# Routed-expert block loop: the down projection moved to plain fp32 with a ten-entry weight ring, and its weight, hidden-state and semaphore plumbing reworked

A Trainium2 kernel in raw Bass, reviewed for correctness before it was run.

## The reference

~~~python
import numpy as np
import jax
import jax.numpy as jnp
def _softmax(x, axis=-1):
    return jax.nn.softmax(x, axis=axis)
def _gelu(x):
    return jax.nn.gelu(x, approximate=True)
def _silu(x):
    return jax.nn.silu(x)
def _sigmoid(x):
    return jax.nn.sigmoid(x)
def _layernorm(x, axis=-1, eps=1e-05):
    m = jnp.mean(x, axis=axis, keepdims=True)
    v = jnp.var(x, axis=axis, keepdims=True)
    return (x - m) / jnp.sqrt(v + eps)
def _scatter_add(tgt, idx, src, axis=0):
    return tgt.at[idx].add(src)
def _segment_sum(src, seg, n):
    return jax.ops.segment_sum(src, seg, n)
kernel_name = 'mk_flamingo_gated_d1_seqx_r8_895510'
def setup_inputs(seed: int=0):
    np.random.seed(seed)
    _w = jnp.asarray
    def _rec_inputs():
        import jax
        import jax.numpy as jnp
        _rk = jax.random.key(seed)
        x = -0.0002928 + 1 * jax.random.normal(jax.random.fold_in(_rk, 1), (32, 64, 256), jnp.float32)
        _lenS = 64 - jax.random.randint(jax.random.fold_in(_rk, 7), (32,), 0, max(1, 64 // 4) + 1, jnp.int32)
        _lenS2 = 64 - jax.random.randint(jax.random.fold_in(_rk, 8), (32,), 0, max(1, 64 // 4) + 1, jnp.int32)
        _ctx_2048P = jax.random.normal(jax.random.fold_in(_rk, 11), (32, 16, 256), jnp.float32)
        _ctx_2048c = jax.random.dirichlet(jax.random.fold_in(_rk, 511), 0.3 * jnp.ones((16,), jnp.float32), (32, 64))
        _ctx_2048t = jnp.einsum('bsk,bkd->bsd', _ctx_2048c, _ctx_2048P)
        _ctx_2048t = _ctx_2048t * jax.lax.rsqrt(jnp.mean(jnp.square(_ctx_2048t)) + 1e-12) * 0.953939
        ctx_2048 = -1.39393e-06 + 0.999914 * (_ctx_2048t + 0.3 * jax.random.normal(jax.random.fold_in(_rk, 611), (32, 64, 256), jnp.float32))
        _g = jax.random.normal(jax.random.fold_in(_rk, 9001), (2, 1), jnp.float32)
        _g = jnp.sign(_g) * jnp.maximum(jnp.abs(_g), 1.0) + (_g == 0) * 1.0
        g_xattn = _g[0]
        g_ffn = _g[1]
        return (x, ctx_2048, g_xattn, g_ffn)
    x, ctx_2048, g_xattn, g_ffn = _rec_inputs()
    def _L0_xattn_setup():
        import jax, jax.numpy as jnp
        import numpy as np
        B, S, E, NH = (2, 128, 256, 16)
        DH = E // NH
        EPS = 1e-06
        def _mlstm_forward(q, k, v, Wi, bi, Wf, bf, ln_scale):
            b, s, e = q.shape
            nh = Wi.shape[1]
            dh = e // nh
            x = jnp.concatenate([q, k, v], axis=-1)
            ig = (x @ Wi + bi).transpose(0, 2, 1)[..., None]
            fg = (x @ Wf + bf).transpose(0, 2, 1)[..., None]
            split = lambda t: t.reshape(b, s, nh, dh).transpose(0, 2, 1, 3)
            qh, kh, vh = (split(q), split(k), split(v))
            log_f = jax.nn.log_sigmoid(fg)
            log_f_cum = jnp.concatenate([jnp.zeros((b, nh, 1, 1), q.dtype), jnp.cumsum(log_f, axis=2)], axis=2)
            fg_mat = log_f_cum - jnp.transpose(log_f_cum, (0, 1, 3, 2))
            ltr = jnp.tril(jnp.ones((s, s), dtype=bool))
            log_fg = jnp.where(ltr, fg_mat[:, :, 1:, 1:], -jnp.inf)
            log_D = log_fg + jnp.transpose(ig, (0, 1, 3, 2))
            max_log_D = jnp.max(log_D, axis=-1, keepdims=True)
            D = jnp.exp(log_D - max_log_D)
            qk = jnp.einsum('bhsd,bhtd->bhst', qh, kh) / jnp.sqrt(jnp.asarray(dh, q.dtype))
            C = qk * D
            normalizer = jnp.maximum(jnp.abs(C.sum(-1, keepdims=True)), jnp.exp(-max_log_D))
            Cn = C / (normalizer + EPS)
            h = jnp.einsum('bhst,bhtd->bhsd', Cn, vh)
            mu = h.mean(-1, keepdims=True)
            var = ((h - mu) ** 2).mean(-1, keepdims=True)
            hn = (h - mu) * jax.lax.rsqrt(var + EPS)
            hn = hn * ln_scale.reshape(1, nh, 1, dh)
            return hn.transpose(0, 2, 1, 3).reshape(b, s, e)
        key = jax.random.key(seed)
        ks = jax.random.split(key, 6)
        q = jax.random.normal(ks[0], (B, S, E), dtype=jnp.float32)
        k = jax.random.normal(ks[1], (B, S, E), dtype=jnp.float32)
        v = jax.random.normal(ks[2], (B, S, E), dtype=jnp.float32)
        Wi = jax.random.normal(ks[3], (3 * E, NH), dtype=jnp.float32) * 0.02
        bi = jax.random.normal(ks[4], (NH,), dtype=jnp.float32) * 0.1
        Wf = jax.random.normal(ks[5], (3 * E, NH), dtype=jnp.float32) * 0.02
        bf = jnp.linspace(3.0, 6.0, NH, dtype=jnp.float32)
        ln_scale = jnp.ones((E,), dtype=jnp.float32)
        return {'q': q, 'k': k, 'v': v, 'Wi': Wi, 'bi': bi, 'Wf': Wf, 'bf': bf, 'ln_scale': ln_scale}
    _L0_xattn_all = _L0_xattn_setup()
    _L0_xattn_in = {k: v for k, v in _L0_xattn_all.items() if k in ('Wi', 'bi', 'Wf', 'bf', 'ln_scale')}
    del _L0_xattn_all
    def _L0_ffn_setup():
        import jax, jax.numpy as jnp
        import numpy as np
        TOP_K = 4
        key = jax.random.key(seed)
        ks = jax.random.split(key, 8)
        B, S, H = (1, 128, 256)
        E, I = (60, 176)
        I_SH = 704
        s = 0.02
        return {'hidden_states': jax.random.normal(ks[0], (B, S, H), jnp.float32), 'gate_w': jax.random.normal(ks[1], (E, H), jnp.float32) * s, 'shared_gate_w': jax.random.normal(ks[2], (1, H), jnp.float32) * s, 'w13': jax.random.normal(ks[3], (E, 2 * I, H), jnp.float32) * s, 'w2': jax.random.normal(ks[4], (E, H, I), jnp.float32) * s, 'se_gate_up_w': jax.random.normal(ks[5], (2 * I_SH, H), jnp.float32) * s, 'se_down_w': jax.random.normal(ks[6], (H, I_SH), jnp.float32) * s}
    _L0_ffn_all = _L0_ffn_setup()
    _L0_ffn_in = {k: v for k, v in _L0_ffn_all.items() if k in ('gate_w', 'shared_gate_w', 'w13', 'w2', 'se_gate_up_w', 'se_down_w')}
    del _L0_ffn_all
    return {'x': x, 'ctx_2048': ctx_2048, 'g_xattn': g_xattn, 'g_ffn': g_ffn, 'L0_xattn_Wi': _L0_xattn_in['Wi'], 'L0_xattn_bi': _L0_xattn_in['bi'], 'L0_xattn_Wf': _L0_xattn_in['Wf'], 'L0_xattn_bf': _L0_xattn_in['bf'], 'L0_xattn_ln_scale': _L0_xattn_in['ln_scale'], 'L0_ffn_gate_w': _L0_ffn_in['gate_w'], 'L0_ffn_shared_gate_w': _L0_ffn_in['shared_gate_w'], 'L0_ffn_w13': _L0_ffn_in['w13'], 'L0_ffn_w2': _L0_ffn_in['w2'], 'L0_ffn_se_gate_up_w': _L0_ffn_in['se_gate_up_w'], 'L0_ffn_se_down_w': _L0_ffn_in['se_down_w']}
def reference(x, ctx_2048, g_xattn, g_ffn, L0_xattn_Wi, L0_xattn_bi, L0_xattn_Wf, L0_xattn_bf, L0_xattn_ln_scale, L0_ffn_gate_w, L0_ffn_shared_gate_w, L0_ffn_w13, L0_ffn_w2, L0_ffn_se_gate_up_w, L0_ffn_se_down_w):
    import jax
    import jax.numpy as jnp
    def _L0_xattn_ref(q, k, v, Wi, bi, Wf, bf, ln_scale):
        import jax, jax.numpy as jnp
        import numpy as np
        B, S, E, NH = (2, 128, 256, 16)
        DH = E // NH
        EPS = 1e-06
        def _mlstm_forward(q, k, v, Wi, bi, Wf, bf, ln_scale):
            b, s, e = q.shape
            nh = Wi.shape[1]
            dh = e // nh
            x = jnp.concatenate([q, k, v], axis=-1)
            ig = (x @ Wi + bi).transpose(0, 2, 1)[..., None]
            fg = (x @ Wf + bf).transpose(0, 2, 1)[..., None]
            split = lambda t: t.reshape(b, s, nh, dh).transpose(0, 2, 1, 3)
            qh, kh, vh = (split(q), split(k), split(v))
            log_f = jax.nn.log_sigmoid(fg)
            log_f_cum = jnp.concatenate([jnp.zeros((b, nh, 1, 1), q.dtype), jnp.cumsum(log_f, axis=2)], axis=2)
            fg_mat = log_f_cum - jnp.transpose(log_f_cum, (0, 1, 3, 2))
            ltr = jnp.tril(jnp.ones((s, s), dtype=bool))
            log_fg = jnp.where(ltr, fg_mat[:, :, 1:, 1:], -jnp.inf)
            log_D = log_fg + jnp.transpose(ig, (0, 1, 3, 2))
            max_log_D = jnp.max(log_D, axis=-1, keepdims=True)
            D = jnp.exp(log_D - max_log_D)
            qk = jnp.einsum('bhsd,bhtd->bhst', qh, kh) / jnp.sqrt(jnp.asarray(dh, q.dtype))
            C = qk * D
            normalizer = jnp.maximum(jnp.abs(C.sum(-1, keepdims=True)), jnp.exp(-max_log_D))
            Cn = C / (normalizer + EPS)
            h = jnp.einsum('bhst,bhtd->bhsd', Cn, vh)
            mu = h.mean(-1, keepdims=True)
            var = ((h - mu) ** 2).mean(-1, keepdims=True)
            hn = (h - mu) * jax.lax.rsqrt(var + EPS)
            hn = hn * ln_scale.reshape(1, nh, 1, dh)
            return hn.transpose(0, 2, 1, 3).reshape(b, s, e)
        return _mlstm_forward(q, k, v, Wi, bi, Wf, bf, ln_scale)
    def _L0_ffn_ref(hidden_states, gate_w, shared_gate_w, w13, w2, se_gate_up_w, se_down_w):
        import jax, jax.numpy as jnp
        import numpy as np
        TOP_K = 4
        orig_shape = hidden_states.shape
        E, H = gate_w.shape
        I = w2.shape[2]
        x = hidden_states.reshape(-1, H)
        M = x.shape[0]
        gu = x @ se_gate_up_w.T
        I_sh = se_down_w.shape[1]
        shared = jax.nn.silu(gu[:, :I_sh]) * gu[:, I_sh:] @ se_down_w.T
        shared = shared * jax.nn.sigmoid(x @ shared_gate_w.T)
        logits = x @ gate_w.T
        probs = jax.nn.softmax(logits.astype(jnp.float32), axis=-1)
        weights, sel = jax.lax.top_k(probs, TOP_K)
        cw = jnp.zeros((M, E), jnp.float32).at[jnp.arange(M)[:, None], sel].add(weights)
        def step(acc, ews):
            w13_e, w2_e, cw_e = ews
            gu_e = x @ w13_e.T
            h = jax.nn.silu(gu_e[:, :I]) * gu_e[:, I:]
            return (acc + cw_e[:, None] * (h @ w2_e.T), None)
        sparse, _ = jax.lax.scan(step, jnp.zeros((M, H), jnp.float32), (w13, w2, cw.T))
        return (shared + sparse).reshape(orig_shape)
    x = x + jnp.tanh(g_xattn[0]) * _L0_xattn_ref(_layernorm(x, axis=-1), ctx_2048, ctx_2048, L0_xattn_Wi, L0_xattn_bi, L0_xattn_Wf, L0_xattn_bf, L0_xattn_ln_scale)
    x = x + jnp.tanh(g_ffn[0]) * _L0_ffn_ref(_layernorm(x, axis=-1), L0_ffn_gate_w, L0_ffn_shared_gate_w, L0_ffn_w13, L0_ffn_w2, L0_ffn_se_gate_up_w, L0_ffn_se_down_w)
    return x
_drawn_inputs = setup_inputs
def setup_inputs(seed=0):
    import zlib
    import numpy as np
    out = dict(_drawn_inputs(seed))
    spreads = {'L0_xattn_ln_scale': (1.0, 0.2)}
    factors = {'L0_xattn_bi': 64.0,
     'L0_xattn_Wf': 4.55,
     'L0_ffn_gate_w': 8.0,
     'L0_ffn_shared_gate_w': 8.0,
     'L0_ffn_w13': 8.0,
     'L0_ffn_w2': 8.0,
     'L0_ffn_se_gate_up_w': 6.647,
     'L0_ffn_se_down_w': 6.644}
    for name, (base, spread) in spreads.items():
        noise = np.random.default_rng([zlib.crc32(name.encode()), seed]).standard_normal(out[name].shape)
        drawn = base * np.exp(spread * noise) if base else spread * noise
        out[name] = jnp.asarray(drawn.astype(out[name].dtype))
    for name, factor in factors.items():
        out[name] = (out[name] * factor).astype(out[name].dtype)
    return out
~~~

## The kernel before

This version passed the check below.

Parts that the change does not touch are left out, as marked.

~~~python
import concourse.bass as bass
from concourse import mybir
from contextlib import ExitStack
class SharedSems:
    def __init__(self, sem):
        self.xs_in = [sem(f"xs_in{p}") for p in range(2)]
        self.sgu_done = sem("sgu_done")
        self.ssg_ready = sem("ssg_ready")
        self.sh_ready = sem("sh_ready")
        self.shT_done = sem("shT_done")
        self.shT_ready = sem("shT_ready")
        self.sy_done = sem("sy_done")
        self.sy_out = sem("sy_out")
def flamingo_layer(nc, x, ctx, w_i, b_i, w_f, b_f, ln_scale, g_x, g_f,
                   router_w, w13, w2, se_w13, se_w2, consts, out):
    fp32, fp32r, bf16, i32, u32 = (
        mybir.dt.float32, mybir.dt.float32r, mybir.dt.bfloat16, mybir.dt.int32, mybir.dt.uint32)
    ALU, ACT, AX = mybir.AluOpType, mybir.ActivationFunctionType, mybir.AxisListType
    P = 128
    N, E = x.shape
    S = 64
    T = N // P
    NH = w_i.shape[1]
    DH = E // NH
    KC = E // P
    TG = P // NH
    G = T // TG
    NG = 2 * NH
    VW = DH + 1
    PAD = S // 2
    CT = 4
    DEPTH = 2
    NEG = -3.0e38
    NR = router_w.shape[1]
    NE = NR - 1
    K4 = 4
    I2 = w13.shape[1] // KC
    I = I2 // 2
    IH = I // 2
    SUB = se_w13.shape[0] // P
    WB = 4
    NB = (N * K4 - NE) // P + NE
# ... lines 43 to 47 left out
    g_dram = nc.dram_tensor("g_dram", (2 * T * NH, S), fp32).ap()
    slot_x = nc.dram_tensor("slot_x", (NB * P, E), fp32).ap()
    slot_y = nc.dram_tensor("slot_y", (NB * P, E), fp32).ap()
    with ExitStack() as stack:
        def sb(name, shape, dt=fp32, scope=stack):
            return scope.enter_context(nc.sbuf_tensor(name, shape, dt))
        def sem(name):
            return stack.enter_context(nc.semaphore(name))
        bank = stack.enter_context(nc.psum_tensor("bank", [P, 8, 512], fp32))
# ... lines 57 to 61 left out
        HC = P // DH
# ... lines 63 to 92 left out
        VB = NH // 2 * 2 * 2 * VW
# ... lines 94 to 97 left out
        NZ = 31
        ZW = NB * E // NZ
# ... lines 100 to 120 left out
        EP = 32
# ... lines 122 to 125 left out
        PACK, KIND = NE, NE * NE
# ... lines 127 to 140 left out
        TA, TB, TC = 4, 6, 6
# ... lines 142 to 155 left out
        def after(eng, step_sem, ins):
            steps[step_sem.name] = steps.get(step_sem.name, 0) + 1
            ins.then_inc(step_sem, 1)
            eng.wait_ge(step_sem, steps[step_sem.name])
        def paired(eng, step, first=0, last=T):
            with eng.Fori(first // 2, last // 2) as it:
                for p in range(2):
                    step(it * 2 + p, p)
        with nc.Block() as block:
            @block.sync
            def _(sp):
                sp.dma_start(cst[:, :], consts).then_inc(s_c, 16)
                xr = x.rearrange("(t p) e -> p t e", p=P)
                cr = ctx.rearrange("(t p) e -> p t e", p=P)
                def load_ctx(t, p, again=True):
                    if again:
                        sp.wait_ge(tr_done, freed(t))
# ... lines 173 to 191 left out
            def _(dve):
# ... lines 193 to 208 left out
                def norm(t, p):
                    dve.wait_ge(tr_done, freed(t))
                    nc.vector.tensor_scalar(qn[p][:, :], x_all[:, bass.ds(t * E, E)], mv[:, bass.ds(t * 2, 1)],
                                            rstd[:, bass.ds(t, 1)], ALU.subtract, ALU.mult).then_inc(qn_ready, 1)
                def spread(t, p):
                    dve.wait_ge(qkT_ready, done(t))
# ... lines 215 to 228 left out
            def _(act):
# ... lines 230 to 242 left out
                def copy_qkT(t, p):
                    act.wait_ge(tr_done, done(t))
                    act.wait_ge(scores_done, freed(t))
                    nc.scalar.activation(qkT[p][:, :, :], bank[:, 4 + p, :].rearrange("p (c s) -> p c s", s=P),
                                         ACT.Copy).then_inc(qkT_ready, 1)
                def copy_out(t, p):
                    act.wait_ge(gates_done, done(t))
                    nc.scalar.activation(gates[:, bass.ds(t * NG, NG)], bank[:, 6 + p, 0:NG], ACT.Copy).then_inc(gates_out, 1)
                    act.wait_ge(scores_done, done(t))
                    dst = s_all[:, bass.ds(t * NH * S, NH * S)].rearrange("p (c m) -> p c m", c=KC)
                    nc.scalar.activation(dst, bank[:, 2 * p:2 * p + 2, :], ACT.Copy).then_inc(scores_out, 1)
                def step(t, p):
                    copy_qkT(t + 1, 1 - p)
# ... lines 256 to 307 left out
        with nc.Block() as block:
            @block.vector
            def _(dve):
# ... lines 311 to 314 left out
                dve.wait_ge(l_ready, 1)
                nc.vector.scalar_tensor_tensor(th(lf[:, :]), f, 0.0, th(sc), ALU.min, ALU.subtract).then_inc(lf_ready, 1)
                dve.wait_ge(f_done, 1)
                nc.vector.tensor_tensor(th(a_all[:, :]), gates3[:, :, 0:NH], th(bank[:, 0, 0:T * NH]), ALU.subtract).then_inc(a_ready, 1)
                nc.vector.tensor_copy(fcum[:, :], bank[:, 0, 0:T * NH])
                dve.wait_ge(aT_done, 1)
# ... lines 321 to 341 left out
            def _(pe):
                pe.wait_ge(lf_ready, 1)
                nc.tensor.matmul(bank[:, 0, 0:T * NH], tri_seq, lf[:, :], start=True, stop=True).then_inc(f_done, 1)
                pe.wait_ge(a_ready, 1)
                for g in range(G):
# ... lines 347 to 365 left out
        NCH = CT * NH
        NQ = T // CT
        DB = len(dd)
# ... lines 369 to 373 left out
        with nc.Block() as block:
# ... lines 375 to 389 left out
            def _(pool):
# ... lines 391 to 396 left out
                pool.wait_ge(s_v, 16 * 4)
                def spread(t, p, d, rounds, first):
                    pool.wait_ge(gb_in[p], rounds * 32)
                    if not first:
                        pool.wait_ge(h_done, t - DB + 1 + DEPTH)
                    pool.tensor_tensor(hs3(dd[d][:, :]), a_all[:, bass.ds(t * NH, NH)].unsqueeze(2).to_broadcast([P, NH, S]),
                                       hs3(gb[p][:, :]), ALU.subtract).then_inc(d_ready, 1)
                    for b in range(2):
                        ins = pool.tensor_tensor(vbd[d][:, :, b, :, 0:DH],
# ... lines 406 to 432 left out
            def _(dve):
# ... lines 434 to 443 left out
                PER = 8
# ... lines 445 to 542 left out
        early.close()
        se13 = sb("se13", [P, SUB, KC * I2])
        se2 = sb("se2", [IH, SUB, 2 * E])
        middle = stack.enter_context(ExitStack())
        xn_all = sb("xn_all", [P, T * E], scope=middle)
# ... lines 548 to 554 left out
        with nc.Block() as block:
            @block.vector
            def _(dve):
# ... lines 558 to 569 left out
                def norm(t, p):
                    dve.wait_ge(xT_done, freed(t))
                    dve.wait_ge(xn_kept, freed(t))
                    nc.vector.tensor_scalar(qn[p][:, :], x_all[:, bass.ds(t * E, E)], mv[:, bass.ds(t * 2, 1)],
                                            rstd[:, bass.ds(t, 1)], ALU.subtract, ALU.mult).then_inc(xn_ready, 1)
                paired(dve, norm)
            @block.gpsimd
# ... lines 577 to 583 left out
            def _(act):
# ... lines 585 to 588 left out
                act.dma_start(se13[:, :, :], se_w13.rearrange("(j p) n -> p j n", p=P)).then_inc(s_se, 16)
                act.dma_start(se2[:, :, :], se_w2.rearrange("(j p) n -> p j n", p=IH)).then_inc(s_se, 16)
                act.wait_ge(r5_in, 1)
                nc.scalar.activation(rstd[:, :], rstd[:, :], ACT.Sqrt).then_inc(r5_sq, 1)
                def copy_xT(t, p, rounds):
# ... lines 594 to 596 left out
                    nc.scalar.activation(qkT[p][:, 0:KC, :], bank[:, 4 + p, 0:E].rearrange("p (c s) -> p c s", s=P),
                                         ACT.Copy).then_inc(xT_copied, 1)
                def copy_lg(t, p):
                    act.wait_ge(lg_done, done(t))
                    nc.scalar.activation(lg_all[:, bass.ds(t * NR, NR)], bank[:, 6 + p, 0:NR], ACT.Copy).then_inc(lg_out, 1)
                copy_xT(0, 0, 1)
                with act.Fori(0, T // 2 - 1) as it:
# ... lines 604 to 611 left out
            def _(sp):
# ... lines 613 to 617 left out
                for p in range(2):
                    sp.wait_ge(xT_st[p], 16 * (T // 2) + 16)
            @block.tensor
            def _(pe):
                pe.sem_inc(xT_done, DEPTH)
                pe.sem_inc(lg_done, DEPTH)
                pe.wait_ge(s_r, 32)
                def transposes(t, p):
                    pe.wait_ge(xn_ready, done(t))
                    pe.wait_ge(xT_copied, freed(t))
                    for c in range(KC):
                        ins = nc.tensor.transpose(bank[:, 4 + p, c * P:(c + 1) * P], qn[p][:, c * P:(c + 1) * P], ident)
                    ins.then_inc(xT_done, 1)
                def logits(t, p):
                    pe.wait_ge(xT_copied, done(t))
                    pe.wait_ge(lg_out, freed(t))
                    for c in range(KC):
                        ins = nc.tensor.matmul(bank[:, 6 + p, 0:NR], qkT[p][:, c, :], rw[:, c, :], start=(c == 0), stop=(c == KC - 1))
                    ins.then_inc(lg_done, 1)
                def step(t, p):
# ... lines 638 to 642 left out
                logits(T - 1, 1)
        def up(p, xt_buf, w, at_w):
            for c in range(KC):
                ins = nc.tensor.matmul(bank[:, p, 0:I2], xt_buf[:, c, :], w[:, at_w + c * I2:at_w + (c + 1) * I2],
                                       start=(c == 0), stop=(c == KC - 1))
            return ins
        def turn(p):
            for c in range(2):
                ins = nc.tensor.transpose(bank[0:IH, 4 + p, c * P:(c + 1) * P], hb[p][:, c * IH:(c + 1) * IH], ident)
            return ins
        def down(p, ybank, w, at_w, first, last):
            for c in range(2):
                ins = nc.tensor.matmul(bank[:, ybank, 0:E], hT[p][:, c, :], w[:, at_w + c * E:at_w + (c + 1) * E],
                                       start=(first and c == 0), stop=(last and c == 1))
            return ins
        def shared_sems(stage):
            return SharedSems(lambda name: sem(f"{name}_{stage}"))
        R = 2 * SUB
        def shared_loads(sp, f, first, tiles):
            def load(t, p):
                sp.dma_start(xT[p][:, :, :].rearrange("p c s -> p (c s)"), xT_all[:, bass.ds((t + first) * E, E)]).then_inc(f.xs_in[p], 16)
            load(0, 0)
            load(1, 1)
            with sp.Fori(1, tiles // 2) as it:
                for p in range(2):
# ... lines 668 to 682 left out
        def pe_down(pe, f, s, t, j):
            if j % SUB == 0:
                pe.wait_ge(f.sy_out, freed(t))
            pe.wait_ge(f.shT_ready, done(s))
            ins = down(j % 2, 6 + j // SUB, se2[:, j % SUB, :], 0, j % SUB == 0, j % SUB == SUB - 1)
            ins.then_inc(f.sy_done, 1)
        def shared_step(pe, f, it, j, lag):
            s = it * R + j
            pe_up(pe, f, s, j, it + 1)
            if lag or j >= 1:
                pe_turn(pe, f, s - 1, (j - 1) % R)
            if lag or j >= 2:
                t2 = it * 2 + (j - 2) // SUB if j >= 2 else it * 2 - 1
                pe_down(pe, f, s - 2, t2, (j - 2) % R)
# ... lines 697 to 701 left out
        def shared_products(pe, f, tiles):
# ... lines 703 to 705 left out
            with pe.Fori(1, tiles // 2) as it:
                for j in range(R):
                    shared_step(pe, f, it, j, True)
            shared_end(pe, f, tiles)
        def silu(act, f, s, p):
# ... lines 711 to 713 left out
        def copy_hT(act, f, s, p):
            act.wait_ge(f.shT_done, done(s))
            act.wait_ge(f.sy_done, freed(s))
            nc.scalar.activation(hT[p][:, :, :], bank[0:IH, 4 + p, 0:2 * P].rearrange("p (c s) -> p c s", s=P),
                                 ACT.Copy).then_inc(f.shT_ready, 1)
        def shared_copies(act, f, tiles):
            n = tiles * SUB
# ... lines 721 to 729 left out
        def gate_up(eng, f, s, p, up_half):
            eng.wait_ge(f.ssg_ready, done(s))
            eng.wait_ge(f.shT_done, freed(s))
            eng.tensor_tensor(hb[p][:, :], sg[p][:, :], up_half, ALU.mult).then_inc(f.sh_ready, 1)
        def keep(dve, f, t, p, first):
            dve.wait_ge(f.sy_done, done(t * SUB + SUB - 1))
            xs = x_all[:, bass.ds((t + first) * E, E)]
            return nc.vector.scalar_tensor_tensor(xs, bank[:, 6 + p, 0:E], sgate[:, bass.ds(t + first, 1)], xs, ALU.mult, ALU.add).then_inc(f.sy_out, 1)
        def tn(v, n=NE):
            return v.rearrange("p (t n) -> p t n", n=n)
        e_in, e_out, oh_ready, count_done, count_out, rank_done, rank_out, eob_ready, eobT_done, slots_ready = (
            sem(n) for n in ("e_in", "e_out", "oh_ready", "count_done", "count_out", "rank_done", "rank_out", "eob_ready", "eobT_done", "slots_ready"))
        f6 = shared_sems(6)
        HB = T // 2
        with nc.Block() as block:
            @block.vector
            def _(dve):
# ... lines 747 to 753 left out
                step(ins)
                nc.vector.tensor_tensor(tn(prob), lg[:, :, 0:NE], top[:, :, 0].unsqueeze(2).to_broadcast([P, T, NE]), ALU.subtract)
                step(nc.vector.tensor_copy(topf[:, :, :], topi[:, :, 0:K4]))
                nc.vector.tensor_copy(sgate[:, :], lg[:, :, NE])
                nc.vector.tensor_tensor(tn(wk[:, :], K4), top[:, :, 0:K4], top[:, :, 0].unsqueeze(2).to_broadcast([P, T, K4]), ALU.subtract).then_inc(e_in, 1)
                for k in range(K4):
                    ins = nc.vector.tensor_tensor(tn(oh[k]), iota_e.unsqueeze(1).to_broadcast([P, T, NE]),
# ... lines 761 to 833 left out
                nc.vector.scalar_tensor_tensor(expert, rank, float(PACK), expert, ALU.mult, ALU.add)
                step(nc.vector.tensor_tensor(fresh[:, 1:P], rank[:, 1:P], rank[:, 0:P - 1], ALU.subtract))
                step(nc.vector.tensor_tensor(kind, kind, expert, ALU.add))
                nc.vector.tensor_tensor(first_of[0:1, :], fresh, kind, ALU.mult)
# ... lines 838 to 845 left out
            def _(act):
# ... lines 847 to 849 left out
                def copy_y(t):
                    act.wait_ge(f6.sy_done, done(t * SUB + SUB - 1))
                    nc.scalar.activation(ysh[:, t * E:(t + 1) * E], bank[:, 6 + t % 2, 0:E], ACT.Copy).then_inc(f6.sy_out, 1)
                def silu_and_up(s, p):
                    act.wait_ge(f6.sgu_done, done(s))
                    act.wait_ge(f6.sh_ready, freed(s))
                    nc.scalar.activation(sg[p][:, :], bank[:, p, 0:I], ACT.Silu)
                    nc.scalar.activation(ub[p][:, :], bank[:, p, I:I2], ACT.Copy).then_inc(f6.ssg_ready, 1)
                silu_and_up(0, 0)
                for s in range(TA * SUB):
# ... lines 860 to 870 left out
                copy_y(TA - 1)
            @block.tensor
            def _(pe):
                def over_experts(lhs):
                    for b in range(2):
                        for q in range(K4):
                            ins = nc.tensor.matmul(bank[:, 2 + b, 0:HB * NE], lhs[:, :], oh[q][:, b * HB * NE:(b + 1) * HB * NE],
                                                   start=(q == 0), stop=(q == K4 - 1))
                    return ins
                pe.wait_ge(s_se, 32)
                shared_start(pe, f6)
# ... lines 882 to 893 left out
                for k in range(2):
                    ins = nc.tensor.matmul(bank[0:1, 2, k * P:(k + 1) * P], eord[:, k:k + 1], ident, start=True, stop=True)
                ins.then_inc(eobT_done, 1)
        scattered, rest_cleared = sem("scattered"), sem("rest_cleared")
        f7 = shared_sems(7)
        with nc.Block() as block:
# ... lines 900 to 910 left out
            def _(sp):
                shared_loads(sp, f7, TA, TB)
                last = sp.value_load(last_round[0:1, 0:1], min_val=N * K4 // P // WB - 1, max_val=NB // WB - 1)
                with sp.Fori(N * K4 // P // WB, NB // WB) as it:
                    with sp.If(it <= last):
# ... lines 916 to 919 left out
                sp.wait_ge(rest_cleared, 16 * (NB - N * K4 // P) // WB)
            @block.tensor
            def _(pe):
                shared_products(pe, f7, TB)
# ... lines 924 to 927 left out
            def _(dve):
                dve.sem_inc(f7.sh_ready, DEPTH)
                dve.sem_inc(f7.sy_out, DEPTH)
                def tile(t, p, lag):
                    for j in range(SUB):
                        gate_up(dve, f7, t * SUB + j, j % 2, bank[:, j % 2, I:I2])
                        if j == 2 and lag:
                            keep(dve, f7, t - 1, 1 - p, TA)
                tile(0, 0, False)
                for t in range(TA):
                    xs = x_all[:, t * E:(t + 1) * E]
                    nc.vector.scalar_tensor_tensor(xs, ysh[:, t * E:(t + 1) * E], sgate[:, t:t + 1], xs, ALU.mult, ALU.add)
                tile(1, 1, True)
                with dve.Fori(1, TB // 2) as it:
                    for p in range(2):
                        tile(it * 2 + p, p, True)
                keep(dve, f7, TB - 1, 1, TA)
        r_in = [sem(f"r_in{b}") for b in range(WB)]
        y_st = [sem(f"y_st{b}") for b in range(WB)]
        w_in = [sem(f"w_in{k}") for k in range(2)]
        hi_ready, lo_ready, lo2_ready, xhi_ready, stored = sem("hi_ready"), sem("lo_ready"), sem("lo2_ready"), sem("xhi_ready"), sem("stored")
        bx_done, bx_ready, bgu_done, bsg_ready, bh_ready, bhT_done, bhi_ready, bhT_ready, by_done, by_ready = (
            sem(n) for n in ("bx_done", "bx_ready", "bgu_done", "bsg_ready", "bh_ready", "bhT_done", "bhi_ready", "bhT_ready",
                             "by_done", "by_ready"))
        LOOK = 3
        RW = LOOK + 2
        middle.close()
        RAW = 4
        wa_raw = sb("wa_raw", [P, RAW * KC * I2])
        wb_raw = sb("wb_raw", [IH, RAW * 2 * E])
        wa_hi, wa_lo = (sb(n, [P, RW * KC * I2], fp32r) for n in ("wa_hi", "wa_lo"))
        wb_hi, wb_lo = (sb(n, [IH, RW * 2 * E], fp32r) for n in ("wb_hi", "wb_lo"))
        xg = [sb(f"xg{b}", [P, E]) for b in range(WB)]
        yb = [sb(f"yb{b}", [P, E]) for b in range(WB)]
        xT_hi, xT_lo = ([sb(f"{n}{p}", [P, KC, P], fp32r) for p in range(2)] for n in ("xT_hi", "xT_lo"))
        hT_hi, hT_lo = ([sb(f"{n}{p}", [IH, 2, P], fp32r) for p in range(2)] for n in ("hT_hi", "hT_lo"))
        def in_use(eng, first, step):
            last = eng.value_load(last_round[0:1, 0:1], min_val=N * K4 // P // WB - 1, max_val=NB // WB - 1)
            with eng.Fori(first, NB // WB) as it:
                with eng.If(it <= last):
                    step(it, last)
            return last
        def first_word(eng, i):
            return eng.value_load(first_of[0:1, bass.ds(i, 1)], min_val=0, max_val=3 * KIND - 1)
        def at_first(eng, word, step):
            def of_kind(k):
                q = eng.snap(word // PACK % PACK, min_val=0, max_val=NE - 1)
                e = eng.snap(word % PACK, min_val=0, max_val=NE - 1)
                step(q, k, e)
            with eng.If(word >= KIND):
                with eng.If(word >= 2 * KIND):
                    of_kind(1)
                with eng.Else():
                    of_kind(0)
        def entry(q, n, entries=RW):
            return bass.ds((q % entries) * n, n)
        def raw_and_split(q):
            return ((wa_raw[:, entry(q, KC * I2, RAW)], wa_hi[:, entry(q, KC * I2)], wa_lo[:, entry(q, KC * I2)]),
                    (wb_raw[:, entry(q, 2 * E, RAW)], wb_hi[:, entry(q, 2 * E)], wb_lo[:, entry(q, 2 * E)]))
        with nc.Block() as block:
            @block.sync
            def _(sp):
                for k in range(2):
                    sp.sem_inc(w_in[k], 32)
                def load_rows(i, b):
                    if not isinstance(i, int) or i >= WB:
                        sp.wait_ge(bx_done, i - WB + 1 + DEPTH)
                    sp.dma_start(xg[b][:, :], slot_x[bass.ds(i * P, P), :]).then_inc(r_in[b], 16)
                def load_weights(i):
                    def load(q, k, e):
                        sp.wait_ge(lo_ready, q + 1)
                        sp.wait_ge(lo2_ready, q + 1)
                        sp.wait_ge(w_in[k], (q // 2) * 32 + 32)
                        sp.dma_start(wa_raw[:, entry(q, KC * I2, RAW)], w13[bass.ds(e * P, P), :]).then_inc(w_in[k], 16)
                        sp.dma_start(wb_raw[:, entry(q, 2 * E, RAW)], w2[bass.ds(e * IH, IH), :]).then_inc(w_in[k], 16)
                    at_first(sp, first_word(sp, i), load)
                for i in range(LOOK):
                    load_weights(i)
                def round_(it, _):
                    for b in range(WB):
                        load_rows(it * WB + b, b)
                        load_weights(it * WB + b + LOOK)
                round_(0, None)
                in_use(sp, 1, round_)
            @block.gpsimd
            def _(pool):
                pool.sem_inc(lo_ready, RAW)
                pool.sem_inc(lo2_ready, RAW)
                def split(q, k, e):
                    pool.wait_ge(hi_ready, q + 1)
                    for (raw, hi, lo), ready in zip(raw_and_split(q), (lo_ready, lo2_ready)):
                        pool.tensor_tensor(lo, raw, hi.bitcast(fp32), ALU.subtract).then_inc(ready, 1)
                def round_(it, _):
                    for b in range(WB):
                        at_first(pool, first_word(pool, it * WB + b), split)
                in_use(pool, 0, round_)
            @block.tensor
            def _(pe):
                pe.sem_inc(bx_done, DEPTH)
                pe.sem_inc(bgu_done, DEPTH)
                pe.sem_inc(bhT_done, DEPTH)
                pe.sem_inc(by_done, DEPTH)
                def three(out_, lhs_hi, lhs_lo, rhs_hi, rhs_lo, first, last):
                    passes = ((lhs_hi, rhs_hi), (lhs_hi, rhs_lo), (lhs_lo, rhs_hi))
                    for k, (a, b) in enumerate(passes):
                        ins = nc.tensor.matmul(out_, a, b, start=(first and k == 0), stop=(last and k == 2))
                    return ins
                def rows(i, b, rounds):
                    pe.wait_ge(r_in[b], rounds * 16)
                    pe.wait_ge(bx_ready, freed(i))
                    for c in range(KC):
                        ins = nc.tensor.transpose(bank[:, 2 + b % 2, c * P:(c + 1) * P], xg[b][:, c * P:(c + 1) * P], ident)
                    ins.then_inc(bx_done, 1)
                def pe_up(i, b, q):
                    pe.wait_ge(bx_ready, done(i))
                    pe.wait_ge(bh_ready, freed(i))
                    pe.wait_ge(lo_ready, q + 1 + RAW)
                    first = pe.snap((q % RW) * (KC * I2), min_val=0, max_val=(RW - 1) * KC * I2)
                    for c in range(KC):
                        at = bass.ds(first + c * I2, I2)
                        ins = three(bank[:, b % 2, 0:I2], xT_hi[b % 2][:, c, :], xT_lo[b % 2][:, c, :], wa_hi[:, at], wa_lo[:, at],
                                    c == 0, c == KC - 1)
                    ins.then_inc(bgu_done, 1)
                def pe_turn(i, b):
                    pe.wait_ge(bh_ready, done(i))
                    pe.wait_ge(bhT_ready, freed(i))
                    turn(b % 2).then_inc(bhT_done, 1)
                def pe_down(i, b, q):
                    pe.wait_ge(lo2_ready, q + 1 + RAW)
                    pe.wait_ge(bhT_ready, done(i))
                    pe.wait_ge(by_ready, freed(i))
                    first = pe.snap((q % RW) * (2 * E), min_val=0, max_val=(RW - 1) * 2 * E)
                    for c in range(2):
                        at = bass.ds(first + c * E, E)
                        ins = three(bank[:, 6 + b % 2, 0:E], hT_hi[b % 2][:, c, :], hT_lo[b % 2][:, c, :], wb_hi[:, at], wb_lo[:, at],
                                    c == 0, c == 1)
                    ins.then_inc(by_done, 1)
                def body(it, lag, last):
                    for b in range(WB):
                        i = it * WB + b
                        word = pe.value_load(ordinals_of[0:1, bass.ds(i, 1)], min_val=0, max_val=NE * NE - 1)
                        if b < WB - 1:
                            rows(i + 1, b + 1, it + 1)
                        elif last is None:
                            rows(i + 1, 0, it + 2)
                        else:
                            with pe.If(it < last):
                                rows(i + 1, 0, it + 2)
                        pe_up(i, b, word // PACK)
                        if lag or b >= 1:
                            pe_turn(i - 1, (b - 1) % WB)
                        if lag or b >= 2:
                            pe_down(i - 2, (b - 2) % WB, word % PACK)
                rows(0, 0, 1)
                body(0, False, None)
                last = in_use(pe, 1, lambda it, last: body(it, True, last))
                word = pe.value_load(ordinals_of[0:1, bass.ds(last * WB + WB + 1, 1)], min_val=0, max_val=NE * NE - 1)
                word2 = pe.value_load(ordinals_of[0:1, bass.ds(last * WB + WB, 1)], min_val=0, max_val=NE * NE - 1)
                pe_turn(last * WB + WB - 1, WB - 1)
                pe_down(last * WB + WB - 2, WB - 2, word2 % PACK)
                pe_down(last * WB + WB - 1, WB - 1, word % PACK)
            @block.scalar
            def _(act):
                act.sem_inc(bsg_ready, DEPTH)
                act.sem_inc(bhi_ready, DEPTH)
                act.sem_inc(by_ready, DEPTH)
                def split(q, k, e):
                    act.wait_ge(w_in[k], (q // 2) * 32 + 64)
                    for raw, hi, lo in raw_and_split(q):
                        ins = nc.scalar.activation(hi, raw, ACT.Copy)
                    ins.then_inc(hi_ready, 1)
                def silu(i, b):
                    act.wait_ge(bgu_done, done(i))
                    act.wait_ge(bh_ready, freed(i))
                    nc.scalar.activation(sg[b % 2][:, :], bank[:, b % 2, 0:I], ACT.Silu).then_inc(bsg_ready, 1)
                def copy_hT(i, b):
                    act.wait_ge(bhT_done, done(i))
                    act.wait_ge(by_done, freed(i))
                    nc.scalar.activation(hT_hi[b % 2][:, :, :], bank[0:IH, 4 + b % 2, 0:2 * P].rearrange("p (c s) -> p c s", s=P),
                                         ACT.Copy).then_inc(bhi_ready, 1)
                def copy_y(i, b, rounds):
                    act.wait_ge(by_done, done(i))
                    if rounds is not None:
                        act.wait_ge(y_st[b], rounds * 16)
                    nc.scalar.activation(yb[b][:, :], bank[:, 6 + b % 2, 0:E], ACT.Copy).then_inc(by_ready, 1)
                def store(i, b):
                    act.wait_ge(by_ready, done(i))
                    act.dma_start(slot_y[bass.ds(i * P, P), :], yb[b][:, :]).then_inc(y_st[b], 16)
                def body(it, lag, again):
                    for b in range(WB):
                        i = it * WB + b
                        word = first_word(act, i + LOOK)
                        silu(i, b)
                        if lag or b >= 1:
                            copy_hT(i - 1, (b - 1) % WB)
                        if lag or b >= 2:
                            rounds = (it if b >= 2 else it - 1) if again or b >= 2 and lag else None
                            copy_y(i - 2, (b - 2) % WB, rounds)
                        at_first(act, word, split)
                        if lag or b >= 2:
                            store(i - 2, (b - 2) % WB)
                for i in range(LOOK):
                    at_first(act, first_word(act, i), split)
                body(0, False, False)
                body(1, True, False)
                last = in_use(act, 2, lambda it, _: body(it, True, True))
                copy_hT(last * WB + WB - 1, WB - 1)
                for b in (WB - 2, WB - 1):
                    copy_y(last * WB + b, b, last)
                    store(last * WB + b, b)
                for b in range(WB):
                    act.wait_ge(y_st[b], last * 16 + 16)
                act.sem_inc(stored, 1)
            @block.vector
            def _(dve):
                dve.sem_inc(bx_ready, DEPTH)
                dve.sem_inc(bh_ready, DEPTH)
                dve.sem_inc(bhT_ready, DEPTH)
                def copy_x(i, b):
                    dve.wait_ge(bx_done, done(i))
                    dve.wait_ge(bgu_done, freed(i))
                    src = bank[:, 2 + b % 2, 0:E].rearrange("p (c s) -> p c s", s=P)
                    nc.vector.tensor_copy(xT_hi[b % 2][:, :, :], src).then_inc(xhi_ready, 1)
                    dve.wait_ge(xhi_ready, i + 1)
                    nc.vector.tensor_tensor(xT_lo[b % 2][:, :, :], src, xT_hi[b % 2][:, :, :].bitcast(fp32), ALU.subtract).then_inc(bx_ready, 1)
                def mul(i, b):
                    dve.wait_ge(bsg_ready, done(i))
                    dve.wait_ge(bhT_done, freed(i))
                    nc.vector.tensor_tensor(hb[b % 2][:, :], sg[b % 2][:, :], bank[:, b % 2, I:I2], ALU.mult).then_inc(bh_ready, 1)
                def rest_hT(i, b):
                    dve.wait_ge(bhi_ready, done(i))
                    dve.wait_ge(by_done, freed(i))
                    nc.vector.tensor_tensor(hT_lo[b % 2][:, :, :], bank[0:IH, 4 + b % 2, 0:2 * P].rearrange("p (c s) -> p c s", s=P),
                                            hT_hi[b % 2][:, :, :].bitcast(fp32), ALU.subtract).then_inc(bhT_ready, 1)
                def round_(it, last):
                    for b in range(WB):
                        i = it * WB + b
                        if b < WB - 1:
                            copy_x(i + 1, b + 1)
                        elif last is None:
                            copy_x(i + 1, 0)
                        else:
                            with dve.If(it < last):
                                copy_x(i + 1, 0)
                        mul(i, b)
                        if last is not None or b >= 1:
                            rest_hT(i - 1, (b - 1) % WB)
                copy_x(0, 0)
                round_(0, None)
                last = in_use(dve, 1, round_)
                rest_hT(last * WB + WB - 1, WB - 1)
        YB = 8
        yg = [b[:, i * E:(i + 1) * E] for b in (dd[2], dd[3]) for i in range(4)]
        yg_in = [sem(f"yg_in{b}") for b in range(YB)]
        added, s_out = sem("added"), sem("s_out")
        f9 = shared_sems(9)
        with nc.Block() as block:
            @block.gpsimd
            def _(pool):
                for c in range(T * K4):
                    if c >= YB:
                        pool.wait_ge(added, c - YB + 1)
                    pool.indirect_dma_start(yg[c % YB], None, slot_y[:, :],
                                            bass.IndirectOffsetOnAxis(slotu[:, c:c + 1], 0)).then_inc(yg_in[c % YB], 16)
            @block.tensor
            def _(pe):
                shared_products(pe, f9, TC)
# ... lines 1195 to 1198 left out
            def _(dve):
# ... lines 1200 to 1210 left out
                for s in range(TC * SUB):
                    gate_up(dve, f9, s, s % 2, bank[:, s % 2, I:I2])
                    add(2 * s)
                    if s % SUB == 2 and s > SUB:
# ... lines 1215 to 1226 left out
def kernel(x, ctx_2048, g_xattn, g_ffn, L0_xattn_Wi, L0_xattn_bi, L0_xattn_Wf, L0_xattn_bf, L0_xattn_ln_scale,
# ... lines 1228 to 1231 left out
    P, S, DH = 128, 64, 16
# ... lines 1233 to 1245 left out
    def swapped(a):
        return np.ascontiguousarray(np.swapaxes(a, -1, -2))
    def width_first(w):
        e, n, k = w.shape
        return swapped(w).reshape(e, k // P, P, n).transpose(0, 2, 1, 3).reshape(e * P, -1)
    def inner_first(w):
        e, k, n = w.shape
        return swapped(w).reshape(e, 2, n // 2, k).transpose(0, 2, 1, 3).reshape(e * n // 2, -1)
    I = L0_ffn_w2.shape[2]
    se_gu = L0_ffn_se_gate_up_w.reshape(2, -1, I, L0_ffn_se_gate_up_w.shape[1])
    se_d = L0_ffn_se_down_w
    arrays = {
# ... lines 1258 to 1261 left out
        "router_w": np.concatenate([swapped(L0_ffn_gate_w), swapped(L0_ffn_shared_gate_w)], axis=1),
        "w13": width_first(L0_ffn_w13), "w2": inner_first(L0_ffn_w2),
        "se_w13": width_first(np.concatenate([se_gu[0], se_gu[1]], axis=1)),
        "se_w2": inner_first(np.swapaxes(se_d.reshape(se_d.shape[0], -1, I), 0, 1)),
# ... lines 1266 to 1269 left out
    aps = {k: nc.dram_tensor(f"in_{k}", v.shape, mybir.dt.from_np(v.dtype), kind="ExternalInput").ap() for k, v in arrays.items()}
    out = nc.dram_tensor("out_0", arrays["x"].shape, mybir.dt.float32, kind="ExternalOutput").ap()
    flamingo_layer(nc, out=out, **aps)
    r = run_bass_kernel_spmd(nc, [{f"in_{k}": v for k, v in arrays.items()}], core_ids=[0])
    return r.results[0]["out_0"].reshape(x.shape)
~~~

## The change

The change drops the hi/lo fp32r split for the expert down projection. `w2` goes by DMA straight into a ten-entry fp32 ring `wb`, and the matmul reuses the shared `down` helper with the persistent `hT` tiles. ScalarE now makes the only copy of the transposed hidden state, so VectorE loses `rest_hT` and GpSimd splits only `w13`. A per-block count `w_ready` replaces the PE's waits on ordinals, and the sync queue guards the ring by waiting on `by_done` of the block ten places back.

~~~diff
--- before.py
+++ after.py
@@ -651,9 +651,9 @@
                 ins = nc.tensor.transpose(bank[0:IH, 4 + p, c * P:(c + 1) * P], hb[p][:, c * IH:(c + 1) * IH], ident)
             return ins
         def down(p, ybank, w, at_w, first, last):
             for c in range(2):
-                ins = nc.tensor.matmul(bank[:, ybank, 0:E], hT[p][:, c, :], w[:, at_w + c * E:at_w + (c + 1) * E],
+                ins = nc.tensor.matmul(bank[:, ybank, 0:E], hT[p][:, c, :], w[:, bass.ds(at_w + c * E, E)],
                                        start=(first and c == 0), stop=(last and c == 1))
             return ins
         def shared_sems(stage):
             return SharedSems(lambda name: sem(f"{name}_{stage}"))
@@ -944,24 +944,23 @@
                 keep(dve, f7, TB - 1, 1, TA)
         r_in = [sem(f"r_in{b}") for b in range(WB)]
         y_st = [sem(f"y_st{b}") for b in range(WB)]
         w_in = [sem(f"w_in{k}") for k in range(2)]
-        hi_ready, lo_ready, lo2_ready, xhi_ready, stored = sem("hi_ready"), sem("lo_ready"), sem("lo2_ready"), sem("xhi_ready"), sem("stored")
-        bx_done, bx_ready, bgu_done, bsg_ready, bh_ready, bhT_done, bhi_ready, bhT_ready, by_done, by_ready = (
-            sem(n) for n in ("bx_done", "bx_ready", "bgu_done", "bsg_ready", "bh_ready", "bhT_done", "bhi_ready", "bhT_ready",
+        hi_ready, lo_ready, w_ready, xhi_ready, stored = sem("hi_ready"), sem("lo_ready"), sem("w_ready"), sem("xhi_ready"), sem("stored")
+        bx_done, bx_ready, bgu_done, bsg_ready, bh_ready, bhT_done, bhT_ready, by_done, by_ready = (
+            sem(n) for n in ("bx_done", "bx_ready", "bgu_done", "bsg_ready", "bh_ready", "bhT_done", "bhT_ready",
                              "by_done", "by_ready"))
         LOOK = 3
         RW = LOOK + 2
         middle.close()
         RAW = 4
         wa_raw = sb("wa_raw", [P, RAW * KC * I2])
-        wb_raw = sb("wb_raw", [IH, RAW * 2 * E])
         wa_hi, wa_lo = (sb(n, [P, RW * KC * I2], fp32r) for n in ("wa_hi", "wa_lo"))
-        wb_hi, wb_lo = (sb(n, [IH, RW * 2 * E], fp32r) for n in ("wb_hi", "wb_lo"))
+        RB = 10
+        wb = sb("wb", [IH, RB * 2 * E])
         xg = [sb(f"xg{b}", [P, E]) for b in range(WB)]
         yb = [sb(f"yb{b}", [P, E]) for b in range(WB)]
         xT_hi, xT_lo = ([sb(f"{n}{p}", [P, KC, P], fp32r) for p in range(2)] for n in ("xT_hi", "xT_lo"))
-        hT_hi, hT_lo = ([sb(f"{n}{p}", [IH, 2, P], fp32r) for p in range(2)] for n in ("hT_hi", "hT_lo"))
         def in_use(eng, first, step):
             last = eng.value_load(last_round[0:1, 0:1], min_val=N * K4 // P // WB - 1, max_val=NB // WB - 1)
             with eng.Fori(first, NB // WB) as it:
                 with eng.If(it <= last):
@@ -981,10 +980,9 @@
                     of_kind(0)
         def entry(q, n, entries=RW):
             return bass.ds((q % entries) * n, n)
         def raw_and_split(q):
-            return ((wa_raw[:, entry(q, KC * I2, RAW)], wa_hi[:, entry(q, KC * I2)], wa_lo[:, entry(q, KC * I2)]),
-                    (wb_raw[:, entry(q, 2 * E, RAW)], wb_hi[:, entry(q, 2 * E)], wb_lo[:, entry(q, 2 * E)]))
+            return wa_raw[:, entry(q, KC * I2, RAW)], wa_hi[:, entry(q, KC * I2)], wa_lo[:, entry(q, KC * I2)]
         with nc.Block() as block:
             @block.sync
             def _(sp):
                 for k in range(2):
@@ -993,34 +991,37 @@
                     if not isinstance(i, int) or i >= WB:
                         sp.wait_ge(bx_done, i - WB + 1 + DEPTH)
                     sp.dma_start(xg[b][:, :], slot_x[bass.ds(i * P, P), :]).then_inc(r_in[b], 16)
                 def load_weights(i):
+                    if not isinstance(i, int) or i >= RB:
+                        sp.wait_ge(by_done, i - RB + 1 + DEPTH)
                     def load(q, k, e):
                         sp.wait_ge(lo_ready, q + 1)
-                        sp.wait_ge(lo2_ready, q + 1)
                         sp.wait_ge(w_in[k], (q // 2) * 32 + 32)
                         sp.dma_start(wa_raw[:, entry(q, KC * I2, RAW)], w13[bass.ds(e * P, P), :]).then_inc(w_in[k], 16)
-                        sp.dma_start(wb_raw[:, entry(q, 2 * E, RAW)], w2[bass.ds(e * IH, IH), :]).then_inc(w_in[k], 16)
+                        sp.dma_start(wb[:, entry(q, 2 * E, RB)], w2[bass.ds(e * IH, IH), :]).then_inc(w_in[k], 16)
                     at_first(sp, first_word(sp, i), load)
                 for i in range(LOOK):
                     load_weights(i)
                 def round_(it, _):
                     for b in range(WB):
                         load_rows(it * WB + b, b)
                         load_weights(it * WB + b + LOOK)
                 round_(0, None)
-                in_use(sp, 1, round_)
+                round_(1, None)
+                in_use(sp, 2, round_)
             @block.gpsimd
             def _(pool):
                 pool.sem_inc(lo_ready, RAW)
-                pool.sem_inc(lo2_ready, RAW)
                 def split(q, k, e):
                     pool.wait_ge(hi_ready, q + 1)
-                    for (raw, hi, lo), ready in zip(raw_and_split(q), (lo_ready, lo2_ready)):
-                        pool.tensor_tensor(lo, raw, hi.bitcast(fp32), ALU.subtract).then_inc(ready, 1)
+                    raw, hi, lo = raw_and_split(q)
+                    pool.tensor_tensor(lo, raw, hi.bitcast(fp32), ALU.subtract).then_inc(lo_ready, 1)
+                    pool.wait_ge(lo_ready, q + 1 + RAW)
                 def round_(it, _):
                     for b in range(WB):
                         at_first(pool, first_word(pool, it * WB + b), split)
+                        pool.sem_inc(w_ready, 1)
                 in_use(pool, 0, round_)
             @block.tensor
             def _(pe):
                 pe.sem_inc(bx_done, DEPTH)
@@ -1040,9 +1041,9 @@
                     ins.then_inc(bx_done, 1)
                 def pe_up(i, b, q):
                     pe.wait_ge(bx_ready, done(i))
                     pe.wait_ge(bh_ready, freed(i))
-                    pe.wait_ge(lo_ready, q + 1 + RAW)
+                    pe.wait_ge(w_ready, i + 1)
                     first = pe.snap((q % RW) * (KC * I2), min_val=0, max_val=(RW - 1) * KC * I2)
                     for c in range(KC):
                         at = bass.ds(first + c * I2, I2)
                         ins = three(bank[:, b % 2, 0:I2], xT_hi[b % 2][:, c, :], xT_lo[b % 2][:, c, :], wa_hi[:, at], wa_lo[:, at],
@@ -1052,17 +1053,11 @@
                     pe.wait_ge(bh_ready, done(i))
                     pe.wait_ge(bhT_ready, freed(i))
                     turn(b % 2).then_inc(bhT_done, 1)
                 def pe_down(i, b, q):
-                    pe.wait_ge(lo2_ready, q + 1 + RAW)
                     pe.wait_ge(bhT_ready, done(i))
                     pe.wait_ge(by_ready, freed(i))
-                    first = pe.snap((q % RW) * (2 * E), min_val=0, max_val=(RW - 1) * 2 * E)
-                    for c in range(2):
-                        at = bass.ds(first + c * E, E)
-                        ins = three(bank[:, 6 + b % 2, 0:E], hT_hi[b % 2][:, c, :], hT_lo[b % 2][:, c, :], wb_hi[:, at], wb_lo[:, at],
-                                    c == 0, c == 1)
-                    ins.then_inc(by_done, 1)
+                    down(b % 2, 6 + b % 2, wb, (q % RB) * (2 * E), True, True).then_inc(by_done, 1)
                 def body(it, lag, last):
                     for b in range(WB):
                         i = it * WB + b
                         word = pe.value_load(ordinals_of[0:1, bass.ds(i, 1)], min_val=0, max_val=NE * NE - 1)
@@ -1088,24 +1083,23 @@
                 pe_down(last * WB + WB - 1, WB - 1, word % PACK)
             @block.scalar
             def _(act):
                 act.sem_inc(bsg_ready, DEPTH)
-                act.sem_inc(bhi_ready, DEPTH)
+                act.sem_inc(bhT_ready, DEPTH)
                 act.sem_inc(by_ready, DEPTH)
                 def split(q, k, e):
                     act.wait_ge(w_in[k], (q // 2) * 32 + 64)
-                    for raw, hi, lo in raw_and_split(q):
-                        ins = nc.scalar.activation(hi, raw, ACT.Copy)
-                    ins.then_inc(hi_ready, 1)
+                    raw, hi, lo = raw_and_split(q)
+                    nc.scalar.activation(hi, raw, ACT.Copy).then_inc(hi_ready, 1)
                 def silu(i, b):
                     act.wait_ge(bgu_done, done(i))
                     act.wait_ge(bh_ready, freed(i))
                     nc.scalar.activation(sg[b % 2][:, :], bank[:, b % 2, 0:I], ACT.Silu).then_inc(bsg_ready, 1)
                 def copy_hT(i, b):
                     act.wait_ge(bhT_done, done(i))
                     act.wait_ge(by_done, freed(i))
-                    nc.scalar.activation(hT_hi[b % 2][:, :, :], bank[0:IH, 4 + b % 2, 0:2 * P].rearrange("p (c s) -> p c s", s=P),
-                                         ACT.Copy).then_inc(bhi_ready, 1)
+                    nc.scalar.activation(hT[b % 2][:, :, :], bank[0:IH, 4 + b % 2, 0:2 * P].rearrange("p (c s) -> p c s", s=P),
+                                         ACT.Copy).then_inc(bhT_ready, 1)
                 def copy_y(i, b, rounds):
                     act.wait_ge(by_done, done(i))
                     if rounds is not None:
                         act.wait_ge(y_st[b], rounds * 16)
@@ -1141,9 +1135,8 @@
             @block.vector
             def _(dve):
                 dve.sem_inc(bx_ready, DEPTH)
                 dve.sem_inc(bh_ready, DEPTH)
-                dve.sem_inc(bhT_ready, DEPTH)
                 def copy_x(i, b):
                     dve.wait_ge(bx_done, done(i))
                     dve.wait_ge(bgu_done, freed(i))
                     src = bank[:, 2 + b % 2, 0:E].rearrange("p (c s) -> p c s", s=P)
@@ -1153,13 +1146,8 @@
                 def mul(i, b):
                     dve.wait_ge(bsg_ready, done(i))
                     dve.wait_ge(bhT_done, freed(i))
                     nc.vector.tensor_tensor(hb[b % 2][:, :], sg[b % 2][:, :], bank[:, b % 2, I:I2], ALU.mult).then_inc(bh_ready, 1)
-                def rest_hT(i, b):
-                    dve.wait_ge(bhi_ready, done(i))
-                    dve.wait_ge(by_done, freed(i))
-                    nc.vector.tensor_tensor(hT_lo[b % 2][:, :, :], bank[0:IH, 4 + b % 2, 0:2 * P].rearrange("p (c s) -> p c s", s=P),
-                                            hT_hi[b % 2][:, :, :].bitcast(fp32), ALU.subtract).then_inc(bhT_ready, 1)
                 def round_(it, last):
                     for b in range(WB):
                         i = it * WB + b
                         if b < WB - 1:
@@ -1169,14 +1157,11 @@
                         else:
                             with dve.If(it < last):
                                 copy_x(i + 1, 0)
                         mul(i, b)
-                        if last is not None or b >= 1:
-                            rest_hT(i - 1, (b - 1) % WB)
                 copy_x(0, 0)
                 round_(0, None)
-                last = in_use(dve, 1, round_)
-                rest_hT(last * WB + WB - 1, WB - 1)
+                in_use(dve, 1, round_)
         YB = 8
         yg = [b[:, i * E:(i + 1) * E] for b in (dd[2], dd[3]) for i in range(4)]
         yg_in = [sem(f"yg_in{b}") for b in range(YB)]
         added, s_out = sem("added"), sem("s_out")
~~~

## The check

The check is the build for the chip, then a run in the instruction-level simulator with its race detector on. The run must end, and the outputs must be finite and agree with the reference within bounds. The ways it can end:

A. it passes
B. a data race: two accesses to the same memory (SBUF, PSUM or DRAM) that nothing orders, a PSUM bank conflict among them
C. a semaphore race: a wait that different increments can meet, or an increment or clear that is not ordered with a wait and can change what the wait sees
D. deadlock or hang: instructions wait on each other for ever, whether the build finds the cycle, the simulator stops, or the run times out
E. NaN or inf turns up in an output or on the way
F. wrong values: finite, but they differ from the reference by more than the check allows
G. a read of memory that was never written or still holds another tile's data, or an access out of bounds
H. the build refuses the kernel: no space, an operand or instruction that the hardware rules do not allow, or a check of the builder such as low-precision accumulation
I. the chip stops the program with an error

## The review, before the run

Sizes: E=256, KC=2, I=176, I2=352, IH=88, NE=60, WB=4, LOOK=3, RW=5, RAW=4, RB=10, DEPTH=2. `done(i)` is read as i+1+DEPTH and `freed(i)` as i+1, which matches the written-out waits.

**`wb` reuse (highest risk).** The DMA for ordinal q overwrites the entry of ordinal q-10. Its first block is i, and each of the nine ordinals between has at least one block, so the last block of q-10 is at most i-10. `sp.wait_ge(by_done, i - RB + 1 + DEPTH)` means block i-10 has finished its down product. Static i below 10 skips the wait, and there q<10, so nothing is overwritten. Round 1 is unrolled (i=7..10; i=10 waits for 3, block 0). The loop starts at 2, where i=11 waits for 4, block 1. `last` is at least 15, so unrolling round 1 is legal.

**`wb` arrival.** `pe_down` has no weight wait of its own. The chain is both DMAs, then `act.wait_ge(w_in[k], (q // 2) * 32 + 64)`, `hi_ready`, Pool, `w_ready`, and `pe.wait_ge(w_ready, i + 1)` in `pe_up(i)`. That precedes `pe_down(i)` in PE order. The count is 32 initial plus 32 per load of that parity, so 64 + 32*(q//2) means both DMAs landed.

**`w_ready`.** `sem_inc` is a sequencer instruction and says nothing about completion of the preceding subtract. `pool.wait_ge(lo_ready, q + 1 + RAW)` closes that: RAW initial plus q+1 subtracts. Pool increments once for every block from round 0 through `last`, 4*(last+1) in all, which equals the PE's largest wait.

**`wa_*` rings.** ScalarE overwrites `wa_hi` for block i after `silu(i-3)`, hence after `bgu_done` of i-3, while the old reader is at most i-5. Pool's `lo` follows through `hi_ready`. Raw reuse waits for `lo_ready` >= q+1, so subtract q-4 is complete.

**`hT` and banks 4/5.** PE `turn(i)` waits `bhT_ready` freed, which is ScalarE's copy of i-2. `copy_hT` waits `bhT_done` done and `by_done` freed before overwriting `hT`. `pe_down` waits `bhT_ready` done. The seed moved to `act.sem_inc(bhT_ready, DEPTH)`, so one engine owns all its increments. VectorE no longer touches these banks. Banks 0/1, 2/3 and 6/7 keep their handshakes.

**`hT` lifetime.** Its allocation is not shown. It is used in stages 6 and 7 and again through f9 after `middle.close()`, beside the still-live `sg`, `hb` and `first_of`, so it should be persistent. A `middle` scope would alias the new tiles; this is the one point not closed by a visible line.

**Deadlock.** At row n, sync may wait for down of n-7. That needs PE step n-5, whose rows (through n-4) and weights (through n-5) are already issued, and ScalarE's copy at step n-6, whose split concerns block n-3, also loaded. The tail waits for block `last*4-4`, finished in an earlier PE step. No cycle.

**Indices.** The offset is (word % 60 % 10)*512 + c*256, at most 4864, and 4864+256 = 5120 = RB*2*E. `word % PACK` is the true ordinal, since the old code used it in a count wait. `bass.ds` with plain integers is already used for static `keep` and `load_rows` calls, so the shared stage is unchanged.

**Space and dtype.** `wb` takes 20480 bytes per partition; about 32 KiB of old tiles go. Both down operands are fp32, as in the shared path. One `start` and one `stop` per bank fit the accumulation rule in the Trainium skill's "PSUM — Partial Sum Buffer".

**Numerics.** Plain fp32 replaces three fp32r products and omits no term, so accuracy should not fall.

**Leftovers.** No use of `bhi_ready`, `lo2_ready`, `hT_hi`, `hT_lo` or `wb_raw` remains in the lines shown.

The place deserving the least trust is the indirect `wb` ordering: one ring freed by `by_done` and published only through ScalarE and Pool.

Chances: A 88%, B 4%, C 1%, D 2%, E 0.5%, F 1%, G 1%, H 2%, I 0.5%.

Forecast: A.

## The result

The version passed the check.

## Why

The run ended clean with the race detector on and the values inside the bounds. It gives one verdict for the whole kernel, so the reasons below come from reading the code. Every slip named is not run.

**Reuse of a `wb` entry.** Ordinal q overwrites ordinal q-10. If q starts at block i, the last block of q-10 is at most i-10. `sp.wait_ge(by_done, i - RB + 1 + DEPTH)` waits for i-9 down products on top of the seed of 2, which is blocks 0 through i-10.

A second path reaches the same point. `sp.wait_ge(lo_ready, q + 1)` means the subtract of q-4 is finished. Let q-4 start at block j. ScalarE splits block j after `silu(j-3)`, so `pe_up(j-3)` is complete, and `pe_down(j-6)` stands before it in PE order. The last block of q-10 is at most j-6. That much leans on matmuls completing in program order, as the Trainium skill's "TensorE: Matmul & The Clock Gate" states. In the same `body` step ScalarE also runs `copy_y(j-5)` ahead of that split, and `copy_y` waits for the down product of block j-5, so the path holds by a count as well and would still reach the old reader with nine entries. With eight entries the old reader could be block j-4, which this path does not cover, and the `by_done` wait in `load_weights` would have to order it.

**Arrival of `wb`.** `pe_down` has lost its weight wait. ScalarE still waits for `(q // 2) * 32 + 64`. That is the seed of 32 plus 32 for each load of that parity through q, so it covers both DMAs, although ScalarE now reads only `wa_raw`. Then come `hi_ready`, Pool, `w_ready` and `pe.wait_ge(w_ready, i + 1)` in `pe_up(i)`, two steps before `pe_down(i)`. A threshold cut by 16, because ScalarE needs only one of the two arrays, could have let the PE read `wb` while its DMA was still writing.

**`w_ready`.** The increment is a separate sequencer instruction. The Trainium skill's "PSUM — Partial Sum Buffer" warns that such an increment does not mark completion of the engine work before it. `pool.wait_ge(lo_ready, q + 1 + RAW)` makes it safe: 4 seeded plus q+1 subtracts. Without that line the PE could read `wa_lo` during the subtract.

The increment also stands outside `split`, once per block. Inside it, there would be at most 60 increments, while the PE waits for at least 64: `last` is at least 15, so there are at least 64 blocks. That would hang.

**`hT` and banks 4 and 5.** The seed of `bhT_ready` moved to ScalarE with the increments, so one queue raises the whole count. `turn(i)` waits for i+1, which is the copies through block i-2. `copy_hT(i)` waits for the down products through block i-2 before it overwrites `hT[b % 2]`. VectorE no longer reads these banks, so removing `rest_hT` leaves no VectorE reader behind.

**Indices and numbers.** The largest start is 9*512 + 256 = 4864, and 256 more columns end exactly at 5120, the width of `wb`. Both down operands are now fp32, as in the shared stage, so no term of the product is dropped.

**Not settled.** The pass does not tell which of the two orderings of `wb` the detector relied on, nor how far the values lie from their bounds. The lifetime of `hT` follows from its use in the shared stages on both sides and from the pass.

## On a chip

The handoffs examined are counted by semaphores, with TensorE program order used in addition, so they show no ordering that depends on simulator timing. Whether the plain fp32 down product rounds on a chip as closely as in the simulator, and what it costs in time against three fp32r passes, rests on nothing shown.

## The review in hindsight

The forecast was right. The deciding step was the block count for `wb`: "the last block of q-10 is at most i-10", set against the `by_done` wait, followed by the arrival chain through `w_in`, `hi_ready` and `w_ready`. It also saw that the bare `sem_inc` needed the extra `lo_ready` wait.

Two small points remain. The place it trusted least, the `wb` ring, was one it had already closed with numbers. It missed that the `lo_ready` wait orders the same reuse a second time, so it rated that place weaker than the code makes it. In the deadlock paragraph it tied ScalarE's copy at step n-6 to the split of block n-3, but in `body` that split stands after the copy. The copy depends on splits only through block n-4, so the conclusion is unchanged.

## What to carry to other kernels

When a consumer loses its own wait on a buffer, follow the remaining chain from the producer's completion to the read, and check that each threshold still covers every transfer that shares the semaphore. When a count moves from one unit to another, here from ordinals to blocks, check that the increment stands on the path taken once per new unit, and that a stand-alone increment follows a wait for, or an explicit drain of, the engine work it announces. For a ring indexed by a derived ordinal, turn the reuse distance into blocks and compare it with the guard.
